# Two-layer transformer with self-attention, cross-attention and gated feed-forward

A Trainium2 kernel in Tile, and a series of changes to it. Each change is traced through the code, then its result is given.

For each of two layers and four batches the kernel runs self-attention, cross-attention and a gated feed-forward, and keeps the residual stream in the SBUF tiles `xs`. Each norm is computed on the vector and GpSimd engines, transposed to put features on partitions, and scaled on its way into a tile `hT` or inside it; column `a * 128 + t * 32 + r` of `hT` is meant for token `t * 128 + a * 32 + r`. Attention scores and values go through eight PSUM banks that `Pace` hands out, and the heads are gathered through DRAM before `project` adds them to `xs`. Small steps wait in chains, each a deque run from its front, and are issued between the matmuls of the running unit. Semaphores follow from the tracked accesses to tiles, while `stage`, `hn_used` and `may_overwrite` guard the order in which steps are issued.

## The inputs

The reference program's inputs, by name, type and shape:

~~~text
x: float32 [4, 512, 320]
ctx_768: float32 [4, 1601, 192]
L0_xattn_n1_g: float32 [320]
L0_xattn_n1_b: float32 [320]
L0_xattn_q1: float32 [320, 320]
L0_xattn_k1: float32 [320, 320]
L0_xattn_v1: float32 [320, 320]
L0_xattn_o1_w: float32 [320, 320]
L0_xattn_o1_b: float32 [320]
L0_xattn_n2_g: float32 [320]
L0_xattn_n2_b: float32 [320]
L0_xattn_q2: float32 [320, 320]
L0_xattn_k2: float32 [192, 320]
L0_xattn_v2: float32 [192, 320]
L0_xattn_o2_w: float32 [320, 320]
L0_xattn_o2_b: float32 [320]
L0_xattn_n3_g: float32 [320]
L0_xattn_n3_b: float32 [320]
L0_xattn_ff_w1: float32 [320, 2560]
L0_xattn_ff_b1: float32 [2560]
L0_xattn_ff_w2: float32 [1280, 320]
L0_xattn_ff_b2: float32 [320]
L1_xattn_n1_g: float32 [320]
L1_xattn_n1_b: float32 [320]
L1_xattn_q1: float32 [320, 320]
L1_xattn_k1: float32 [320, 320]
L1_xattn_v1: float32 [320, 320]
L1_xattn_o1_w: float32 [320, 320]
L1_xattn_o1_b: float32 [320]
L1_xattn_n2_g: float32 [320]
L1_xattn_n2_b: float32 [320]
L1_xattn_q2: float32 [320, 320]
L1_xattn_k2: float32 [192, 320]
L1_xattn_v2: float32 [192, 320]
L1_xattn_o2_w: float32 [320, 320]
L1_xattn_o2_b: float32 [320]
L1_xattn_n3_g: float32 [320]
L1_xattn_n3_b: float32 [320]
L1_xattn_ff_w1: float32 [320, 2560]
L1_xattn_ff_b1: float32 [2560]
L1_xattn_ff_w2: float32 [1280, 320]
L1_xattn_ff_b2: float32 [320]
~~~

## The kernel

This version passes the check below. Parts that the changes do not touch are left out, as marked.

~~~python
from collections import deque
from contextlib import ExitStack
import concourse.bass as bass
import concourse.tile as tile
from concourse import mybir
from concourse.masks import make_identity
from concourse._compat import with_exitstack
F32 = mybir.dt.float32
F32R = mybir.dt.float32r
I32 = mybir.dt.int32
AF = mybir.ActivationFunctionType
ALU = mybir.AluOpType
AX = mybir.AxisListType
PSUM = bass.MemoryType.PSUM
B, N, D = 4, 512, 320
S2, CTX = 1601, 192
H, DH = 20, 16
FF = 4 * D
L = 2
EPS = 1e-5
P = 128
NQ = N // P
W = N // 2
G, HG = 5, 4
GD = HG * DH
SLOT = 32
GT = GD // SLOT
VW = DH + 1
NC2 = (S2 + P - 1) // P
DK = [(0, 0, 112), (1, 112, 112), (2, 224, 96)]
CK = [(0, 0, 96), (1, 96, 96)]
KB = CTX // 32
QT = (NC2 - 1) * 32
TAIL = S2 - 4 * QT
PIECE = 140
HALF = (QT + 32) // 2
NHC = FF // P
AHEAD = 8
PARTS = [(0, 2 * HG), (2 * HG, H)]
FK = [(0, 0, P), (1, P, P)]
REST = D - 2 * P
NAMES = (
    "n1_g n1_b q1 k1 v1 o1_w o1_b n2_g n2_b q2 k2 v2 o2_w o2_b n3_g n3_b ff_w1 ff_b1 ff_w2 ff_b2"
).split()
class Pace:
    def __init__(self):
# ... lines 47 to 52 left out
        self.opens = {}
    def first(self):
        i = min(range(8), key=lambda i: self.free[i])
        assert self.free[i] < 1e8, self.bank_of
        return i
    def give(self, i, t):
        self.bank_of = {n: k for n, k in self.bank_of.items() if k != i}
        self.bank_of[t.tensor.name] = i
        self.opens[i] = self.free[i]
        self.free[i] = 1e9
    def unread(self, t):
        b = self.bank_of[t.tensor.name]
        self.free[b] = self.ready[b]
    def see(self, r):
        i = r.ins
        kind = type(i).__name__
        banks = {self.bank_of.get(x.bass_ap.tensor.name) for x in list(i.ins) + list(i.outs) if hasattr(x, "bass_ap")}
        banks.discard(None)
        sizes = []
        for x in list(i.outs) + list(i.ins):
            if hasattr(x, "bass_ap"):
                n = 1
                for _, k in list(x.ap)[1:]:
                    n *= k
                sizes.append(n)
        if kind == "InstMatmult":
            (b,) = banks
            mode = tuple(i.tile_size or (P, P))
            if mode != self.mode:
                self.at["PE"] = max([self.at["PE"], *self.tiles.values()]) + 0.25
                self.tiles, self.mode = {}, mode
            pos = tuple(i.tile_position or (0, 0))
            self.at["PE"] = max(self.at["PE"], self.opens.get(b, 0.0) + 0.1)
            one = i.ins[0].dtype == F32R
            cost = max(sizes[0] * (1 if one else 4) / 2280, 0.06)
            self.tiles[pos] = max(self.tiles.get(pos, 0.0), self.at["PE"]) + cost
            self.ready[b] = self.tiles[pos]
            return r
        eng = "ACT" if "Activat" in str(i.engine) else "DVE"
        n = max(sizes)
        cost, more, late = (0.112 + n / 1400, 0.16, 0.1) if eng == "ACT" else (0.065 + n / 960, 0.16, 0.17)
        if eng == "DVE" and not banks:
            cost = 0.13 + n / 5900 if "Transpose" in kind else 0.18 + n / 960
        start = max([self.at[eng]] + [self.ready[b] + late for b in banks])
        self.at[eng] = start + cost
        for b in banks:
            self.free[b] = start + cost + more
        return r
def slices(n, k):
    out, at = [], 0
    for i in range(k):
        w = n // k + (i < n % k)
        out.append((at, w))
        at += w
    return out
@with_exitstack
def kernel_body(ctx: ExitStack, tc: tile.TileContext, x, context, ws, out):
    nc = tc.nc
    dma = nc.sync.dma_start
    const = ctx.enter_context(tc.tile_pool(name="const", bufs=1))
    wpool = ctx.enter_context(tc.tile_pool(name="weights", bufs=1))
    one = ctx.enter_context(tc.tile_pool(name="one", bufs=1))
    two = ctx.enter_context(tc.tile_pool(name="two", bufs=2))
    three = ctx.enter_context(tc.tile_pool(name="three", bufs=3))
    dram = ctx.enter_context(tc.tile_pool(name="dram", bufs=1, space=bass.MemoryType.DRAM))
    ps = ctx.enter_context(tc.tile_pool(name="ps", bufs=1, space=PSUM))
    pace_of = Pace()
    see = pace_of.see
    def bank(name, shape=(P, 512)):
        i = pace_of.first()
        t = ps.tile(list(shape), F32, tag=f"bank{i}", name=name)
        pace_of.give(i, t)
        return t
    ctx.enter_context(tc.manual_schedule())
    ident = const.tile([P, P], F32, name="ident")
    make_identity(nc, ident)
    mvs = [const.tile([P, 6, 2], F32, name=f"mv{i}") for i in range(2)]
    for mv in mvs:
        nc.gpsimd.memset(mv[:, NQ:], 1.0)
    columns_of = const.tile([P, NC2 * H * VW + SLOT - VW], F32, name="vals")
    nc.gpsimd.memset(columns_of, 1.0)
    vals = columns_of[:, : NC2 * H * VW].rearrange("p (c h w) -> p c h w", h=H, w=VW)
    nmax = [const.tile([P, (HG + 1) * NQ], F32, name=f"nmax{i}") for i in range(2)]
    for nm in nmax:
        nc.gpsimd.memset(nm[:, HG * NQ :], 0.0)
    kbuf = [const.tile([P, 4 * QT + P], F32, name=f"kT{i}") for i in range(4)]
    qbuf = [const.tile([P, 2, 2, N // 2], F32, name=f"q{i}") for i in range(5)]
    mrows = [const.tile([P, N], F32, name=f"m{i}") for i in range(2)]
    for m in mrows:
        nc.gpsimd.memset(m, 0.0)
    units_of = const.tile([P, P], F32, name="units")
# ... lines 144 to 147 left out
    xrows = [const.tile([P, NQ * D + W3 - D], F32, name=f"x{b}") for b in range(B)]
# ... lines 149 to 152 left out
    def load_x(b):
        src = x[b].rearrange("(c p) d -> p c d", p=P)
        def part(t):
            dma(out=xs[b][:, t], in_=src[:, t])
            loaded[b] = clock["round"] if t == NQ - 1 else 1 << 30
        return [lambda t=t: part(t) for t in range(NQ)]
    wself = wpool.tile([P, 9 * D], F32, name="wself")
    wq1, wk1, wv1 = (wself[:, i * 3 * D : (i + 1) * 3 * D].rearrange("p (k d) -> p k d", d=D) for i in range(3))
    wo = wpool.tile([P, 3, D], F32, name="wo")
    w1 = wpool.tile([P, 2, 2 * FF], F32, name="w1")
# ... lines 163 to 167 left out
    w1r = wpool.tile([P, FF], F32, name="w1r")
    w2 = wpool.tile([P, NHC, D], F32, name="w2")
# ... lines 170 to 177 left out
    own = const.tile([P, 7, N], F32, name="pr")
# ... lines 179 to 185 left out
    def half_place():
        these = outs[at_place["kind"]]
        these.rotate(1)
        return these[0]
    def place():
        these = places[at_place["kind"]]
        at_place["i"] = (at_place["i"] + 1) % len(these)
        return these[at_place["i"]]
    b1 = wpool.tile([P, 2 * NHC], F32, name="b1")
    brow = [wpool.tile([P, D], F32, name=f"brow{i}") for i in range(2)]
    lng = [wpool.tile([P, 3], F32, name=f"lng{i}") for i in range(3)]
    lnb = [wpool.tile([P, 3], F32, name=f"lnb{i}") for i in range(3)]
    loads = deque()
    def now(fs):
        for f in fs:
            f()
    def load_rows(t, w, chunks):
        return [lambda k=k, at=at, n=n: dma(out=t[:n, k, :], in_=w[at : at + n, :]) for k, at, n in chunks]
    def load_columns(t, v, chunks):
        with nc.allow_non_contiguous_dma(reason="a vector's elements go to partitions"):
            for k, at, n in chunks:
                dma(out=t[:n, k : k + 1], in_=v[at : at + n].rearrange("(p o) -> p o", o=1))
    def load_row(t, v):
        dma(out=t, in_=v.rearrange("(o d) -> o d", o=1).to_broadcast([P, D]))
    def load_bias(l, i):
        if i > 2:
            l, i = l + 1, i - 3
        if l < L:
            load_row(brow[(3 * l + i) % 2], ws[l][("o1_b", "o2_b", "ff_b2")[i]])
    def load_norm(l, i):
        for t, v in ((lng[i], ws[l][f"n{i + 1}_g"]), (lnb[i], ws[l][f"n{i + 1}_b"])):
            load_columns(t, v, FK if i == 2 else DK)
            if i == 2:
                for half in range(2):
                    load_columns(t[half * REST :], v, [(2, 2 * P, REST)])
    def load_self(l):
        return [lambda: load_norm(l, 0)] + [
            f for t, n in ((wq1, "q1"), (wk1, "k1"), (wv1, "v1")) for f in load_rows(t, ws[l][n], DK)
        ]
    def load_out(l, name):
        return load_rows(wo, ws[l][name], DK)
    def load_cross(l):
        def quarter(t, n, i):
            dma(out=t[i * 32 : (i + 1) * 32], in_=ws[l][n].rearrange("(k p) d -> p k d", p=32))
# ... lines 230 to 235 left out
    def load_ff(l):
        def small():
            load_norm(l, 2)
            with nc.allow_non_contiguous_dma(reason="a vector's elements go to partitions"):
                dma(out=b1, in_=ws[l]["ff_b1"].rearrange("(c p) -> p c", p=P))
        return [small]
    def load_first(l):
        def last_rows(half):
            dma(
                out=w1r[half * REST : (half + 1) * REST, :],
                in_=ws[l]["ff_w1"][2 * P :, half * FF : (half + 1) * FF],
            )
# ... lines 248 to 311 left out
    ALIKE = ("project", "early", "proj", "values")
    LIGHT = 0.01
    stage = [0] * B
    start = {"on": True}
    def step_bank(shape, name):
        return bank(name, shape)
    def warm(n):
        ps = step_bank([P, 512], "wps")
        for _ in range(n):
            see(nc.tensor.matmul(ps[:, : 4 * P], lhsT=ident, rhs=fill, start=True, stop=True))
        pace_of.unread(ps)
    def yes():
        return True
    def add(chain, cost, f, due, ready=yes, soon=yes):
        chains[chain].append((cost if isinstance(cost, tuple) else (cost,), due, ready, soon, f))
    def late_by(n):
        if clock["tiles"] is None or sum(chains[n][0][0]) < 0.1:
            return 0
        return 0 if (n in ALIKE) == clock["tiles"] else 3
# ... lines 331 to 337 left out
    def run(chain):
        costs, _, ready, _, f = chains[chain].popleft()
        assert ready(), chain
        f()
        clock["credit"] -= sum(costs)
# ... lines 343 to 354 left out
    def next_cost():
        name = pick()
        return None if name is None else sum(chains[name][0][0])
    def tick():
        clock["round"] += 1
        clock["credit"] = max(-2.0, min(4.0, clock["credit"] + pace()))
# ... lines 361 to 390 left out
    def until(test, name):
        while not test():
            assert chains[name], name
            run(name)
    def guess_root(var, a=None):
        a, h, y = (
            a if i == 0 and a is not None else two.tile([P, 3, 3], F32, tag=f"root{i}", name=f"root{i}")[:, :, :2]
            for i in range(3)
        )
        z = two.tile([P, 6], F32, tag="root3", name="root3").rearrange("p (a b) -> p a b", b=2)
# ... lines 401 to 404 left out
        ))
        see(nc.vector.tensor_scalar(y.bitcast(I32), z.bitcast(I32), -1, 0x5F3759DF, ALU.mult, ALU.add))
        eng = nc.vector if start["on"] else nc.gpsimd
        eng.tensor_scalar(h, a, -0.5, None, ALU.mult)
        return h, y, z
    def better_root(h, y, z):
        eng = nc.vector if start["on"] else nc.gpsimd
        eng.tensor_tensor(z, y, y, ALU.mult)
        eng.tensor_tensor(z, z, h, ALU.mult)
        if start["on"]:
            eng.scalar_tensor_tensor(y, z, 1.5, y, ALU.add, ALU.mult)
            return
        eng.tensor_scalar(z, z, 1.5, None, ALU.add)
        eng.tensor_tensor(y, y, z, ALU.mult)
    hn_used = []
    readers = []
    def may_overwrite():
        return len(readers) < 2 or readers[-2]()
    def add_norm(l, b, i, put, done, due):
        xb = xs[b]
        s = {}
        def stats(t):
            if t == 0:
                hn_used.append(b)
                mvs.reverse()
                s["mv"] = mvs[0]
            if t == 0:
                s["plain"] = start["on"]
            if s["plain"]:
                st = three.tile([P, 6], F32, tag="st6", name="st6")
                see(nc.vector.bn_stats(st, xb[:, t, :]))
                see(nc.vector.bn_aggr(s["mv"][:, t, :], st))
                return
            if t == 0:
                s["st"] = two.tile([P, NQ, 6], F32, tag="st24", name="st24")
            see(nc.vector.bn_stats(s["st"][:, t, :], xb[:, t, :]))
        def join():
            s["round"] = -1
            if s["plain"]:
                return
            st, mv = s["st"], s["mv"]
            apart = two.tile([P, NQ], F32, tag="apart", name="apart")
            mean, var = mv[:, :NQ, 0], mv[:, :NQ, 1]
            nc.gpsimd.tensor_tensor(apart, st[:, :, 1], st[:, :, 4], ALU.subtract)
            nc.gpsimd.tensor_tensor(mean, st[:, :, 1], st[:, :, 4], ALU.add)
            nc.gpsimd.tensor_tensor(var, st[:, :, 2], st[:, :, 5], ALU.add)
            nc.gpsimd.tensor_tensor(apart, apart, apart, ALU.mult)
            nc.gpsimd.tensor_scalar(mean, mean, 0.5, None, ALU.mult)
            nc.gpsimd.tensor_scalar(apart, apart, 0.25, None, ALU.mult)
            nc.gpsimd.tensor_scalar(var, var, 1.0 / D, None, ALU.mult)
            nc.gpsimd.tensor_tensor(var, var, apart, ALU.add)
            s["a"] = two.tile([P, 3, 3], F32, tag="root0", name="root0")[:, :, :2]
            nc.gpsimd.tensor_scalar(s["a"], mv[:, :, 1], EPS, None, ALU.add)
            s["round"] = clock["round"]
        def root(step):
            if step == 0:
                s["root"] = guess_root(s["mv"][:, :, 1]) if s["plain"] else guess_root(None, s["a"])
                s["rstd"] = [s["root"][1][:, t // 2, t % 2 : t % 2 + 1] for t in range(NQ)]
            for _ in range(step + 1):
                better_root(*s["root"])
            s["round"] = clock["round"]
        first = i < 2 and b == 0 or i == 0 and (b == 1 or l == 0)
        groups_of = DK if i < 2 else FK + [(2, 2 * P, REST)]
        def normalise(t):
            if t == 0:
                s["turned"] = one.tile([P, 11 * NQ * SLOT], F32, tag="hn", name="hn")
            if first:
                to = s["turned"][:, t * D : (t + 1) * D]
            else:
                s["row"] = one.tile([P, D], F32, tag="row", name="row")
                to = s["row"]
            see(nc.vector.tensor_scalar(
                to, xb[:, t, :], s["mv"][:, t, 0:1], s["rstd"][t], ALU.subtract, ALU.mult,
            ))
            if first and not start["on"]:
                nc.gpsimd.tensor_tensor(xb[:, t, :], xb[:, t, :], brow[(3 * l + i) % 2], ALU.add)
            s["round"] = clock["round"]
        def turn_squares(t):
            blocks = s["turned"].rearrange("p (b t r) -> p b t r", t=NQ, r=SLOT)
            for k, at, n in groups_of:
                nb = (n + SLOT - 1) // SLOT
                see(nc.vector.transpose(
                    blocks[:, 4 * k : 4 * k + nb, t, :],
                    s["row"][:, at : at + nb * SLOT].rearrange("p (b r) -> p b r", r=SLOT),
                ))
            nc.gpsimd.tensor_tensor(xb[:, t, :], xb[:, t, :], brow[(3 * l + i) % 2], ALU.add)
            s["round"] = clock["round"]
        def send(j):
            if j == 0:
                s["hT"] = two.tile([P, 3, N], F32, tag="hT", name="hT")
                readers.append(done)
            nk = sum(n > j * SLOT for _, _, n in groups_of)
            for a in range(P // SLOT):
                rows = slice(a * SLOT, (a + 1) * SLOT)
                to = slice(j * SLOT, (j + 1) * SLOT)
                blocks = s["turned"].rearrange("p (b w) -> p b w", w=P)
                dma(out=s["hT"][to, :nk, a * P : (a + 1) * P], in_=blocks[rows, j : j + 4 * nk - 3 : 4, :])
                if i == 2 and j < 2:
                    to = slice(REST + j * SLOT, REST + (j + 1) * SLOT)
                    dma(out=s["hT"][to, 2, a * P : (a + 1) * P], in_=blocks[rows, 8 + j, :])
            if j == 3:
                hn_used.pop()
            s["round"] = clock["round"]
        def scale(k, n):
            n += REST if n == REST else 0
            hT = s["hT"][:n, k, :]
            see(nc.scalar.activation(hT, hT, AF.Identity, bias=lnb[i][:n, k : k + 1], scale=lng[i][:n, k : k + 1]))
            if k == 2:
                put(s["hT"])
        def turn(k, at, n):
            if k == 0:
                s["hT"] = two.tile([P, 3, N], F32, tag="hT", name="hT")
                readers.append(done)
            ps = step_bank([P, N], "hps")
            tokens = ps.rearrange("p (a t r) -> p t a r", t=NQ, r=SLOT)
            for t in range(NQ):
                see(nc.tensor.transpose(tokens[:n, t], s["turned"][:, t * D + at : t * D + at + n], ident))
            if k == 1 and start["on"]:
                see(nc.vector.tensor_scalar(
                    s["hT"][:n, k, :], ps[:n, :],
                    lng[i][:n, k : k + 1], lnb[i][:n, k : k + 1], ALU.mult, ALU.add,
                ))
            else:
                see(nc.scalar.activation(
                    s["hT"][:n, k, :], ps[:n, :], AF.Identity,
                    bias=lnb[i][:n, k : k + 1], scale=lng[i][:n, k : k + 1],
                ))
            if k == 2:
                hn_used.pop()
                put(s["hT"])
        for t in range(NQ):
            add(
                "norm", LIGHT, lambda t=t: stats(t), due - 28 + t,
                (lambda: stage[b] == 3 * l + i and not hn_used and b in loaded) if t == 0 else yes,
                (lambda: b == 0 or clock["round"] >= loaded[b] + 5) if t == 0 else yes,
            )
        add("norm", 0.0, join, due - 24)
        for step in range(2):
            add(
                "norm", 0.0 if step else LIGHT, lambda step=step: root(step), due - 24 + step, yes,
                lambda: clock["round"] > s["round"],
            )
        for t in range(NQ):
            add(
                "norm", LIGHT, lambda t=t: normalise(t), due - 20 + t, yes,
                (lambda: clock["round"] >= s["round"] + 1) if t == 0 else yes,
            )
            if not first:
                add("norm", LIGHT, lambda t=t: turn_squares(t), due - 20 + t)
        if first:
            for k, at, n in groups_of:
                add(
                    "norm", 0.58, lambda k=k, at=at, n=n: turn(k, at, n), due - 6 + 2 * k,
                    may_overwrite if k == 0 else yes, lambda: clock["round"] >= s["round"] + 1,
                )
            return
        for j in range(0, 4, 2):
            add(
                "norm", 0.0, lambda j=j: (send(j), send(j + 1)), due - 15 + j,
                may_overwrite if j == 0 else yes,
                lambda j=j: clock["round"] >= s["round"] + (1 if j == 0 else 0),
            )
        rest = 6 if i < 2 else 20 if b == 0 else 4
        for order, (k, _, n) in enumerate(groups_of):
            add(
                "norm", LIGHT, lambda k=k, n=n: scale(k, n), due - 6 + 2 * order, yes,
                lambda: clock["round"] >= s["round"] + rest,
            )
    CGRP = [(c0, min(2, NC2 - c0)) for c0 in range(0, NC2, 2)]
    ctx_in = {}
    def load_context(b, i):
        c0, n = CGRP[i]
        t = ctx_room[i % 2]
        rows = min(S2, (c0 + n) * P) - c0 * P
        full = rows // P
        if full:
            dma(
                out=t[:, :full, :],
                in_=context[b, c0 * P : (c0 + full) * P, :].rearrange("(c p) d -> p c d", p=P),
            )
        if rows % P:
            see(nc.vector.memset(t[rows % P // SLOT * SLOT :, full, :], 0.0))
            dma(out=t[: rows % P, full, :], in_=context[b, (c0 + full) * P : S2, :])
        ctx_in[b, i] = t, clock["round"]
    saved = [dram.tile([P, KB, QT + 32], F32, name=f"ctxT{b}") for b in range(B)]
    saved_tail = [dram.tile([CK[0][2], 2, TAIL], F32, name=f"tail{b}") for b in range(B)]
    outs_of = [dram.tile([G, P, N], F32, name=f"outs{b}") for b in range(B)]
    one_over = [dram.tile([H, N], F32, name=f"over{b}") for b in range(B)]
    def add_context(l, b, put, due, free):
        s = {}
        def tiles():
            s["cT"] = one.tile([P, KB, QT + 32], F32, tag="ctxT", name="ctxT")
            s["tail"] = one.tile([CK[0][2], 2, TAIL], F32, tag="tail", name="tail")
        def later(n):
            return lambda: clock["round"] >= s["round"] + n
        def load(k):
            if k == 0:
                tiles()
                dma(out=s["tail"], in_=saved_tail[b])
            dma(out=s["cT"][:, k : k + 2, :], in_=saved[b][:, k : k + 2, :])
            s["round"] = clock["round"]
        def save(k):
            dma(out=saved[b][:, k, :], in_=s["cT"][:, k, :])
            s["round"] = clock["round"]
        if l:
            for k in range(0, KB, 2):
                add("context", 0.0, lambda k=k: load(k), due - 14 + k, free if k == 0 else yes, later(2) if k else yes)
            add("context", 0.0, lambda: put(s), due - 2, yes, later(4))
            return
        def turn(i):
            if i == 0:
                tiles()
            c0, n = CGRP[i]
            t, _ = ctx_in.pop((b, i))
            for c in range(n):
                at = (c0 + c) * 32
                see(nc.vector.transpose(s["cT"][:, :, at : at + 32], t[:, c, :]))
            if i + 2 < len(CGRP):
                load_context(b, i + 2)
            if i + 1 == len(CGRP):
                s["last"] = t
        def tail():
            ps = step_bank([P, 2, P], "cps")
            for k, at, w in CK:
                see(nc.tensor.transpose(ps[:w, k, :TAIL], s["last"][:TAIL, 0, at : at + w], ident[:TAIL, :TAIL]))
            w = CK[0][2]
            see(nc.scalar.copy(s["tail"], ps[:w, :, :TAIL]))
            s["round"] = clock["round"]
            put(s)
        for i in range(len(CGRP)):
            add(
                "context", LIGHT, lambda i=i: turn(i), due - 2 * (len(CGRP) - i), free if i == 0 else yes,
                lambda i=i: clock["round"] >= ctx_in[b, i][1] + 4,
            )
        add("context", 0.3, tail, due)
        add("context", 0.0, lambda: dma(out=saved_tail[b], in_=s["tail"]), due, yes, later(2))
        for k in range(KB):
            add("context", 0.0, lambda k=k: save(k), due, yes, later(2))
    def lead(u):
        if u.i == 0:
            return 0
        return units[u.i - (AHEAD - 1 if u.early else 2 if u.m == 0 else 1)].start
    def tiles_of(n):
        return [(f, min(SLOT, n - f)) for f in range(0, n, SLOT)]
    held = {"open": 0}
    def split(x, high):
        eng = nc.vector if start["on"] else nc.gpsimd
        eng.tensor_scalar(high.bitcast(F32R), x, 1.0, None, ALU.mult)
        eng.tensor_tensor(x, x, high, ALU.subtract)
    def rows_of(t, s):
        return t.rearrange("(r s) n -> s r n", s=2)[s]
# ... lines 656 to 658 left out
    def room(kind):
        n = asked[kind] - 2
        return n < 0 or len(sent[kind]) > n and clock["round"] >= sent[kind][n] + 3
    def empty(kind, left):
        while len(groups[kind]) > left:
            g = groups[kind].popleft()
            while g:
                g.popleft()()
    def stages(kind="stage"):
# ... lines 668 to 674 left out
        else:
            t = two.tile([P, 2, N // 2], F32, tag="stage", name="stage")
# ... lines 677 to 680 left out
        def last():
            done()
            sent[kind].append(clock["round"])
            for u in us:
                setattr(u, name, -9 if start["on"] else clock["round"])
# ... lines 686 to 693 left out
    def ready_at(r):
        return lambda: clock["slots"] > 0 and clock["round"] >= r
    def add_proj(u):
# ... lines 697 to 714 left out
            def free():
                return last is None or last.made["kv" if last.cross else "k"] == G and last.vmade[1] == last.nch
            if u.cross and not u.early:
                add_context(u.l, u.b, lambda s: u.own.update(kv=s["cT"], tail=s["tail"]), keys_due - 3 * apart - 2, free)
            def hold_context():
                until(lambda: "kv" in u.own, "context")
                u.kvT = u.own["kv"]
            def hold():
                until(lambda: "h" in u.own, "norm")
                u.hT = u.own["h"]
                if not u.cross:
                    u.kvT = u.own["h"]
# ... lines 727 to 731 left out
        made = {}
        def queries(part):
            w = N // 2 // parts
            at = [i * (N // 2) + part * w for i in range(2)]
# ... lines 736 to 778 left out
            def move(i):
                queue = (nc.sync, nc.scalar)[i] if start["on"] else nc.sync
                queue.dma_start(
                    out=u.kT[:, u.k0 + i * w : u.k0 + (i + 1) * w],
                    in_=both[i * GD : (i + 1) * GD],
                )
# ... lines 785 to 834 left out
        def unread():
            return u.n < 4 or u.early or attn[u.n - 4].scored == attn[u.n - 4].nch
        def free():
            return all(v.other is None or v.other.scored == v.other.nch for v in mates or [u])
        def add_queries():
            if u.g == 0 and u.cross:
                add(chain, 0.0, hold, due - 4, yes, lambda: "h" in u.own)
            for part in range(parts):
                add(chain, (0.05 + 0.427 / parts,) * 3, lambda part=part: queries(part), units[u.i - 4].start if u.early else due - 2, unread)
# ... lines 844 to 897 left out
            def free(c, user=user):
                return u.kvT is not None and (user is None or user.valued > min(c, user.nch - 1))
# ... lines 900 to 909 left out
    def max_pairs(u):
# ... lines 911 to 915 left out
        u.pm = two.tile([P, NQ, HG, ns], F32, tag="pm", name="pm") if ns > 1 else None
# ... lines 917 to 934 left out
            def reduce():
                for j, ps in zip(heads, pss):
                    see(nc.vector.tensor_reduce(to[:, j : j + 1], ps, AX.X, ALU.max, negate=(ns == 1)))
# ... lines 938 to 949 left out
            def reduce():
                for j, ps in zip(heads, pss):
                    see(nc.vector.tensor_reduce(
                        u.pm[:, :, j, full], ps[:, : NQ * w].rearrange("p (t w) -> p t w", w=w), AX.X, ALU.max
                    ))
# ... lines 955 to 963 left out
    def max_reduce(u):
        if u.pm is not None:
            see(nc.vector.tensor_reduce(
                u.nm.rearrange("p (j t) -> p t j", t=NQ), u.pm, AX.X, ALU.max, negate=True
            ))
    def max_end(u):
        room = two.tile([P, SLOT + 2 * NQ], F32, tag="nm2", name="nm2")
        both = room[:, :SLOT]
        turned = two.tile([P, SLOT], F32, tag="turned", name="turned")
        high, low = (both.rearrange("p (j e t) -> p e j t", j=HG, e=2)[:, e] for e in range(2))
        nm = u.nm.rearrange("p (j t) -> p j t", t=NQ)
        apart = room.rearrange("p (j e t) -> p e j t", j=HG + 1, e=2)[:, 0]
        see(nc.vector.tensor_scalar(apart.bitcast(F32R), u.nmax, 1.0, None, ALU.mult))
        see(nc.vector.tensor_tensor(low, nm, high, ALU.subtract))
        see(nc.vector.transpose(turned, both))
        to = u.mrow.rearrange("(n s) (t i r) -> s i n t r", s=DH, t=NQ, r=SLOT)[0]
        for i in range(P // SLOT):
            queue = (nc.sync, nc.scalar)[i % 2] if start["on"] else nc.sync
            queue.dma_start(out=to[i], in_=turned[i * SLOT : (i + 1) * SLOT, :])
    def add_finish(u):
        now = clock["round"]
        def turn():
            dma(out=outs_of[u.b][u.g], in_=u.o)
            if u.g == G - 1:
                divide()
        def divide():
            s = {"round": clock["round"]}
            room = one.tile([P, N], F32, tag="oturn", name="oturn")
            w = N // 4
            rows = outs_of[u.b].rearrange("g (j s) n -> (g j) s n", s=SLOT)
            def then(n, f, cost=0.0, ready=yes):
                def g():
                    f()
                    s["round"] = clock["round"]
                add("over", cost, g, now - 20, ready, lambda: clock["round"] >= s["round"] + n)
            def load(k, at, n):
                if k == 0:
                    held["open"] += 1
                    s["aT"] = one.tile([P, 3, N], F32, tag="aT", name="aT")
                dma(out=s["aT"][:n, k, :], in_=rows[at // DH : (at + n) // DH, :DH, :])
            def times(k, n):
                nc.gpsimd.tensor_tensor(s["aT"][:n, k, :], s["aT"][:n, k, :], room[:n], ALU.mult)
            def spread(k, at, n):
                dma(
                    out=room[:n],
                    in_=one_over[u.b][at // DH : (at + n) // DH].rearrange("h (o n) -> h o n", o=1).to_broadcast(
                        [n // DH, DH, N]
                    ),
                )
            each = one_over[u.b].rearrange("h (q w) -> (h q) w", w=w)
            then(3, lambda: dma(out=room[: 4 * H, :w], in_=rows[:, DH, :].rearrange("h (q w) -> h q w", w=w)))
            for k, at, n in DK:
                then(1, lambda k=k, at=at, n=n: load(k, at, n), 0.0, (lambda: not held["open"]) if k == 0 else yes)
                if k == 0:
                    then(2, lambda: see(nc.vector.reciprocal(room[: 4 * H, :w], room[: 4 * H, :w])), LIGHT)
                    then(1, lambda: dma(out=each, in_=room[: 4 * H, :w]))
            for k, at, n in DK:
                then(3 if k == 0 else 1, lambda k=k, at=at, n=n: spread(k, at, n))
                then(2, lambda k=k, n=n: times(k, n))
            then(1, lambda: end(s["aT"]))
        def project(aT, t, part):
            cols = slice(part * D // 2, (part + 1) * D // 2)
            ps = step_bank([P, 512], "ops")
            for k, at, n in DK:
                for f, m in tiles_of(P):
                    see(nc.tensor.matmul(
                        ps[f : f + m, : D // 2],
                        lhsT=aT[:n, k, NQ * f + t * SLOT : NQ * f + t * SLOT + m],
                        rhs=wo[:n, k, cols],
                        start=(k == 0),
                        stop=(k == 2),
                    ))
            see(nc.vector.tensor_tensor(xs[u.b][:, t, cols], ps[:, : D // 2], xs[u.b][:, t, cols], ALU.add))
        def end(aT):
            now = clock["round"]
            apart = (u.nch, u.nch // 2) if u.m < B * G - 1 else (1, 0)
            for t in range(NQ):
                for part in range(2):
                    add(
                        "project", (0.317,) * 3, lambda t=t, part=part: project(aT, t, part),
                        now + 6 + apart[0] * t + apart[1] * part, yes, lambda: clock["round"] >= now + 3,
                    )
            add("project", 0.0, done, now + 6 + u.nch * NQ)
        def done():
            held["open"] -= 1
            after(u)
        add("divide", 0.0, turn, now - 20, yes, lambda: clock["round"] >= now + 3)
    late = []
    def flush():
        for f in late:
            f()
        late.clear()
    def round_of(scores, maxima, turn=False):
        todo = [f() for f in scores] + [f() for f in maxima]
        order = []
        for k, (passes, _) in enumerate(todo):
            at = 2 if turn and k >= len(scores) else 0
            for f in passes:
                order.append((at, k, len(order), f))
                at += 1 if len(passes) == 8 or len(passes) == 5 and f is not passes[-1] else 2
        for *_, f in sorted(order, key=lambda x: x[:3]):
            f()
        for _, then in todo:
            then()
    def main(u, give, nxt):
# ... lines 1069 to 1071 left out
        def score(n, j):
            h, cs = u.parts[n]
            r = min(P, u.nkeys - cs[0] * P)
            rows = slice(j * SLOT, (j + 1) * SLOT)
            st = bank("st")
            if h is None:
                rhs = [u.q[rows, :, e] for e in range(2)]
                less = u.mrow[rows, :]
                to = [st[:r, :]]
                whole = st[:r, :]
            else:
                rhs = [u.q[rows, h, e] for e in range(2)]
                less = u.mrow[rows, h * W : (h + 1) * W].rearrange("p (o n) -> p o n", o=1).to_broadcast([SLOT, 2, W])
                to = [st[:r, i * W : (i + 1) * W] for i in range(2)]
                whole = st[:r, :].rearrange("p (o n) -> p o n", o=2)
            def product(e, i):
                at = u.k0 + u.cols[cs[i]]
                see(nc.tensor.matmul(
                    to[i], lhsT=u.kT[rows, at : at + r].bitcast(F32R), rhs=rhs[e].bitcast(F32R), start=(e == 0 and i == 0), stop=False
                ))
            def less_maximum():
                see(nc.tensor.matmul(
                    whole,
                    lhsT=units_of[rows, :r].bitcast(F32R),
# ... lines 1096 to 1099 left out
            def exponential():
                p = place()
                see(nc.scalar.activation(p[:r], st[:r], AF.Exp))
                pr[n, j] = p
            return [lambda e=e, i=i: product(e, i) for e in range(2) for i in range(len(cs))] + [less_maximum], exponential
        last = nxt is None or nxt.kind == "ff"
        def values(n):
            h, cs = u.parts[n]
# ... lines 1108 to 1113 left out
            for i, c in enumerate(cs):
                for j in range(HG):
                    head = (c * H + u.g * HG + j) * VW
                    see(nc.tensor.matmul(
                        ps[j * SLOT : (j + 1) * SLOT, :w],
                        lhsT=columns_of[:r, head : head + SLOT],
# ... lines 1120 to 1127 left out
            if n == 0:
                u.o = three.tile([P, N], F32, tag="o", name="o")
            to, ps = u.o[:, at : at + w], ps[:, :w]
            if cs[0] == 0:
                see((nc.vector.tensor_copy if last else nc.scalar.copy)(to, ps))
            elif last:
                see(nc.vector.tensor_tensor(to, ps, to, ALU.add))
            else:
                vo = place() if h is None else half_place()
                see(nc.scalar.copy(vo, ps))
                nc.gpsimd.tensor_tensor(to, to, vo, ALU.add)
            if n == len(u.parts) - 1:
                add_finish(u)
        for c in range(u.nch):
            extra = []
            if last:
# ... lines 1144 to 1155 left out
            flush()
            late.append(lambda c=c: values(c))
            steps(None, 1 if extra or c == u.nch - 1 else 3)
            for i, e in enumerate(extra[1:]):
                if i and next_cost() is not None:
                    run(pick())
                round_of([], e)
            if not last and c == u.nch - 3:
                max_reduce(nxt)
                max_end(nxt)
            if loads:
                loads.popleft()()
    ff_read = []
    norms = deque(u for u in units if u.g == 0)
    def add_norms(i):
        while norms and norms[0].i <= i + ((2 if norms[0].b else 4) if norms[0].kind == "ff" else AHEAD + 1 if norms[0].early else 6):
            u = norms.popleft()
            if u.kind == "ff":
                add_norm(u.l, u.b, 2, lambda t, u=u: setattr(u, "hT", t), lambda u=u: u in ff_read, u.start - (4 if u.b else 50))
            else:
                def done(u=u):
                    return u.made["q"] == G and (u.cross or u.made["k"] == G and u.vmade[1] == u.nch)
                due = lead(u) - 10
                add_norm(u.l, u.b, int(u.cross), lambda t, u=u: u.own.update(h=t), done, due)
    def ff_main(u, give, nxt):
        done = 0
        def beside(room, n):
            nonlocal done
            if room:
                for extra in give(done, True)[1]:
                    round_of([], extra)
            done += n
            if done == u.steps - 1 and nxt is not None and nxt.kind != "ff":
                max_reduce(nxt)
                max_end(nxt)
            steps(True)
            for _ in range(n - 1):
                steps(False)
        hc = one.tile([P, 5, N], F32, tag="ctxT", name="hid")
        hid = [hc[:, i, :] for i in range(5)]
        def full(c, pss, ahead):
            for i, ps in enumerate(pss):
                for k, at, n in FK:
                    see(nc.tensor.matmul(
                        ps,
                        lhsT=w1[:, k, i * FF + c * P : i * FF + (c + 1) * P],
                        rhs=u.hT[:, k, :].rearrange("p (a t r) -> p t a r", t=NQ, r=SLOT),
                        start=ahead and k == 0,
                        stop=not ahead and k == 1,
                    ))
        def rests(c, pss, ahead):
            for e in range(2):
                for i, ps in enumerate(pss[e]):
                    rows = slice(i * REST, (i + 1) * REST)
                    see(nc.tensor.matmul(
                        ps,
                        lhsT=w1r[rows, (c + e) * P : (c + e + 1) * P],
                        rhs=u.hT[rows, 2, :].rearrange("p (a t r) -> p t a r", t=NQ, r=SLOT),
                        start=ahead,
                        stop=not ahead,
                    ))
        def gate(c, pss):
            gl = mine[5 + c % 2]
            see(nc.scalar.activation(gl, pss[1], AF.Gelu, bias=b1[:, NHC + c : NHC + c + 1]))
            if c >= len(hid):
                hid.append(mine[c - 5])
            see(nc.vector.scalar_tensor_tensor(hid[c], pss[0], b1[:, c : c + 1], gl, ALU.add, ALU.mult))
        def banks():
            return [[bank("fps"), bank("fps")] for e in range(2)]
        pss = None
        for c in range(0, NHC, 2):
# ... lines 1227 to 1230 left out
            for e in range(2):
                if e or ahead:
                    beside(ahead and not e, 2)
                full(c + e, pss[e], not ahead)
# ... lines 1235 to 1240 left out
            for e in range(2):
                gate(c + e, these[e])
        ff_read.append(u)
        for t in range(NQ):
            ps = bank("yps")
            for c in range(NHC):
                see(nc.tensor.matmul(
                    ps[:, :D],
                    lhsT=hid[c][:, t * P : (t + 1) * P],
# ... lines 1250 to 1254 left out
            if u.l == L - 1:
                dma(out=out[u.b, t * P : (t + 1) * P, :], in_=xs[u.b][:, t, :])
            beside(True, 1)
        after(u)
    EARLY = 7
    def before(u):
        if u.kind == "cross" and u.g == 1 and u.b + 1 < B or u.kind == "self" and u.m == EARLY - 2:
            b = u.b + 1 if u.cross else 0
            if u.l == 0:
                load_context(b, 0)
                load_context(b, 1)
        if u.kind == "ff" and u.b == 0 and u.l + 1 < L:
            loads.extend(load_self(u.l + 1))
        if u.kind == "cross" and u.m == B * G - 1:
            loads.extend(load_first(u.l))
        if u.kind == "self" and u.m == EARLY:
            add_context(u.l, 0, lambda s: units[u.i - u.m + B * G].own.update(kv=s["cT"], tail=s["tail"]), u.start + 36, yes)
    def after(u):
        stage[u.b] += 1
# ... lines 1274 to 1283 left out
    def left(v):
        return sum(map(len, v.pairs))
    def at_hand(v):
        return not (v.qwhen is None or v.kwhen is None) and clock["round"] >= max(v.qwhen, v.kwhen) + 3
    def at_once(v):
        chain = "early" if v.early else "proj"
        until(lambda: v.q is not None and v.keyed, chain)
        for group in v.slots:
            while group:
                group.popleft()()
# ... lines 1294 to 1393 left out
_INS = ["x", "ctx_768"] + [f"L{l}_xattn_{n}" for l in range(L) for n in NAMES]
def kernel(**inputs):
# ... lines 1396 to 1402 left out
    for name in _INS:
        a = _np.ascontiguousarray(inputs[name])
        arrays[f"in_{name}_dram"] = a
        args[name] = nc.dram_tensor(
            f"in_{name}_dram", a.shape, _mybir.dt.from_np(a.dtype), kind="ExternalInput"
        ).ap()
    y = nc.dram_tensor("out_0_dram", (B, N, D), F32, kind="ExternalOutput").ap()
# ... lines 1410 to 1415 left out
~~~

## The check

Each version is built for the chip and then run in the instruction-level simulator with its race detector on. The run must end, and the outputs must be finite and agree with the reference within bounds. A version can fail by a data race (a PSUM bank conflict among them), a semaphore race, a deadlock, NaN or inf, wrong values, a read of memory that it has not written, or a refusal by the build. The simulator fills memory that was never written with NaN and refuses most reads of bytes that still belong to an earlier tile. Tile gives a tile its slot at its first write; tiles of one tag take their slots in the order in which the code first writes them, while other ready work may be reordered; a deadlock over slots is found when the kernel is built.

## Change 1, to the kernel above

~~~diff
--- before.py
+++ after.py
@@ -463,7 +463,7 @@
             for _ in range(step + 1):
                 better_root(*s["root"])
             s["round"] = clock["round"]
-        first = i < 2 and b == 0 or i == 0 and (b == 1 or l == 0)
+        first = not (i == 2 and b == 1 or i == 0 and b == 0 and l > 0)
         groups_of = DK if i < 2 else FK + [(2, 2 * P, REST)]
         def normalise(t):
             if t == 0:
@@ -489,21 +489,24 @@
                 ))
             nc.gpsimd.tensor_tensor(xb[:, t, :], xb[:, t, :], brow[(3 * l + i) % 2], ALU.add)
             s["round"] = clock["round"]
-        def send(j):
-            if j == 0:
-                s["hT"] = two.tile([P, 3, N], F32, tag="hT", name="hT")
-                readers.append(done)
-            nk = sum(n > j * SLOT for _, _, n in groups_of)
+        def send():
+            to = columns[b].rearrange("b p a w -> a p b w")
+            blocks = s["turned"].rearrange("p (b w) -> p b w", w=P)
+            nb = 11 if i < 2 else 10
             for a in range(P // SLOT):
-                rows = slice(a * SLOT, (a + 1) * SLOT)
-                to = slice(j * SLOT, (j + 1) * SLOT)
-                blocks = s["turned"].rearrange("p (b w) -> p b w", w=P)
-                dma(out=s["hT"][to, :nk, a * P : (a + 1) * P], in_=blocks[rows, j : j + 4 * nk - 3 : 4, :])
-                if i == 2 and j < 2:
-                    to = slice(REST + j * SLOT, REST + (j + 1) * SLOT)
-                    dma(out=s["hT"][to, 2, a * P : (a + 1) * P], in_=blocks[rows, 8 + j, :])
-            if j == 3:
-                hn_used.pop()
+                dma(out=to[a, :, :nb, :], in_=blocks[a * SLOT : (a + 1) * SLOT, :nb, :])
+            hn_used.pop()
+            s["round"] = clock["round"]
+        def receive():
+            s["hT"] = two.tile([P, 3, N], F32, tag="hT", name="hT")
+            readers.append(done)
+            rows = columns[b].rearrange("b p a w -> (b p) (a w)")
+            dma(out=s["hT"][:, :2, :], in_=rows[: 2 * P].rearrange("(k p) w -> p k w", p=P))
+            if i < 2:
+                dma(out=s["hT"][: 3 * SLOT, 2, :], in_=rows[2 * P : 2 * P + 3 * SLOT])
+            else:
+                for to in range(0, 2 * REST, REST):
+                    dma(out=s["hT"][to : to + REST, 2, :], in_=rows[2 * P : 2 * P + REST])
             s["round"] = clock["round"]
         def scale(k, n):
             n += REST if n == REST else 0
@@ -558,17 +561,12 @@
                     may_overwrite if k == 0 else yes, lambda: clock["round"] >= s["round"] + 1,
                 )
             return
-        for j in range(0, 4, 2):
-            add(
-                "norm", 0.0, lambda j=j: (send(j), send(j + 1)), due - 15 + j,
-                may_overwrite if j == 0 else yes,
-                lambda j=j: clock["round"] >= s["round"] + (1 if j == 0 else 0),
-            )
-        rest = 6 if i < 2 else 20 if b == 0 else 4
+        add("norm", 0.0, send, due - 15, yes, lambda: clock["round"] >= s["round"] + 1)
+        add("norm", 0.0, receive, due - 14, may_overwrite, lambda: clock["round"] >= s["round"] + 2)
         for order, (k, _, n) in enumerate(groups_of):
             add(
                 "norm", LIGHT, lambda k=k, n=n: scale(k, n), due - 6 + 2 * order, yes,
-                lambda: clock["round"] >= s["round"] + rest,
+                lambda: clock["round"] >= s["round"] + 3,
             )
     CGRP = [(c0, min(2, NC2 - c0)) for c0 in range(0, NC2, 2)]
     ctx_in = {}
@@ -589,6 +587,7 @@
     saved = [dram.tile([P, KB, QT + 32], F32, name=f"ctxT{b}") for b in range(B)]
     saved_tail = [dram.tile([CK[0][2], 2, TAIL], F32, name=f"tail{b}") for b in range(B)]
     outs_of = [dram.tile([G, P, N], F32, name=f"outs{b}") for b in range(B)]
+    columns = [dram.tile([12, SLOT, P // SLOT, P], F32, name=f"columns{b}") for b in range(B)]
     one_over = [dram.tile([H, N], F32, name=f"over{b}") for b in range(B)]
     def add_context(l, b, put, due, free):
         s = {}
@@ -1168,10 +1167,10 @@
     ff_read = []
     norms = deque(u for u in units if u.g == 0)
     def add_norms(i):
-        while norms and norms[0].i <= i + ((2 if norms[0].b else 4) if norms[0].kind == "ff" else AHEAD + 1 if norms[0].early else 6):
+        while norms and norms[0].i <= i + (2 if norms[0].kind == "ff" else AHEAD + 1 if norms[0].early else 6):
             u = norms.popleft()
             if u.kind == "ff":
-                add_norm(u.l, u.b, 2, lambda t, u=u: setattr(u, "hT", t), lambda u=u: u in ff_read, u.start - (4 if u.b else 50))
+                add_norm(u.l, u.b, 2, lambda t, u=u: setattr(u, "hT", t), lambda u=u: u in ff_read, u.start - 4)
             else:
                 def done(u=u):
                     return u.made["q"] == G and (u.cross or u.made["k"] == G and u.vmade[1] == u.nch)
~~~

The change sends most norms, feed-forward ones included, through `turn`, and moves the rest through the DRAM buffer `columns` with `send` and `receive`. Two things are to be checked: whether every partition of `hT[:, 2, :]` that `rests` reads is written when `turn` serves `i == 2`, and whether `receive` reads from `columns[b]` only the blocks that `send` wrote, in their order.

For `i == 2` the new `first` is false only at `b == 1`, so the feed-forward norms of batches 0, 2 and 3 use `turn`. Their `groups_of` ends in `(2, 2 * P, REST)`, and the last call, with `n` = 64, writes `s["hT"][:n, k, :]`: partitions 0 to 63 of plane 2. `put` then hands this tile over as `u.hT`.

`rests` takes `rows = slice(i * REST, (i + 1) * REST)`, and at its second `i` reads `u.hT[rows, 2, :]` on partitions 64 to 127. The two slots of tag `hT` have by then served attention norms, whose `turn` with `DK` wrote 96 partitions of plane 2. Partitions 64 to 95 still belong to such a tile, so the read is refused. A chip would multiply those stale features into the gate half.

For `receive`, `send` stores blocks 0 to 10 when `i < 2` and 0 to 9 otherwise. `rows` is block-major, and the reads end at row 352 or 320, which are exactly 11 or 10 blocks. That place holds.

Verdict: it reads memory that it has not written, or goes out of bounds.

Result: the version read memory that it had not written, or went out of bounds.

~~~text
RuntimeError: Attempt to read data for sbuf tensor hT_24999 (id: 333) accessed memory that's potentially conflicting with
  - hT_14780 (line 519, id: 255)
~~~

## Change 2, to the kernel above

~~~diff
--- before.py
+++ after.py
@@ -463,19 +463,20 @@
             for _ in range(step + 1):
                 better_root(*s["root"])
             s["round"] = clock["round"]
-        first = i < 2 and b == 0 or i == 0 and (b == 1 or l == 0)
+        first = not (i == 2 and b == 1 or i == 0 and b == 0 and l > 0)
         groups_of = DK if i < 2 else FK + [(2, 2 * P, REST)]
         def normalise(t):
             if t == 0:
-                s["turned"] = one.tile([P, 11 * NQ * SLOT], F32, tag="hn", name="hn")
+                s["turned"] = one.tile([P, NQ * (D + REST)], F32, tag="hn", name="hn")
             if first:
-                to = s["turned"][:, t * D : (t + 1) * D]
+                to = s["turned"][:, t * (D + REST) : (t + 1) * (D + REST)]
             else:
                 s["row"] = one.tile([P, D], F32, tag="row", name="row")
                 to = s["row"]
-            see(nc.vector.tensor_scalar(
-                to, xb[:, t, :], s["mv"][:, t, 0:1], s["rstd"][t], ALU.subtract, ALU.mult,
-            ))
+            for n, m, at in ((0, D, 0), (D, REST, D - REST))[: 1 + (first and i == 2)]:
+                see(nc.vector.tensor_scalar(
+                    to[:, n : n + m], xb[:, t, at : at + m], s["mv"][:, t, 0:1], s["rstd"][t], ALU.subtract, ALU.mult,
+                ))
             if first and not start["on"]:
                 nc.gpsimd.tensor_tensor(xb[:, t, :], xb[:, t, :], brow[(3 * l + i) % 2], ALU.add)
             s["round"] = clock["round"]
@@ -489,21 +490,24 @@
                 ))
             nc.gpsimd.tensor_tensor(xb[:, t, :], xb[:, t, :], brow[(3 * l + i) % 2], ALU.add)
             s["round"] = clock["round"]
-        def send(j):
-            if j == 0:
-                s["hT"] = two.tile([P, 3, N], F32, tag="hT", name="hT")
-                readers.append(done)
-            nk = sum(n > j * SLOT for _, _, n in groups_of)
+        def send():
+            to = columns[b].rearrange("b p a w -> a p b w")
+            blocks = s["turned"].rearrange("p (b w) -> p b w", w=P)
+            nb = 11 if i < 2 else 10
             for a in range(P // SLOT):
-                rows = slice(a * SLOT, (a + 1) * SLOT)
-                to = slice(j * SLOT, (j + 1) * SLOT)
-                blocks = s["turned"].rearrange("p (b w) -> p b w", w=P)
-                dma(out=s["hT"][to, :nk, a * P : (a + 1) * P], in_=blocks[rows, j : j + 4 * nk - 3 : 4, :])
-                if i == 2 and j < 2:
-                    to = slice(REST + j * SLOT, REST + (j + 1) * SLOT)
-                    dma(out=s["hT"][to, 2, a * P : (a + 1) * P], in_=blocks[rows, 8 + j, :])
-            if j == 3:
-                hn_used.pop()
+                dma(out=to[a, :, :nb, :], in_=blocks[a * SLOT : (a + 1) * SLOT, :nb, :])
+            hn_used.pop()
+            s["round"] = clock["round"]
+        def receive():
+            s["hT"] = two.tile([P, 3, N], F32, tag="hT", name="hT")
+            readers.append(done)
+            rows = columns[b].rearrange("b p a w -> (b p) (a w)")
+            dma(out=s["hT"][:, :2, :], in_=rows[: 2 * P].rearrange("(k p) w -> p k w", p=P))
+            if i < 2:
+                dma(out=s["hT"][: 3 * SLOT, 2, :], in_=rows[2 * P : 2 * P + 3 * SLOT])
+            else:
+                for to in range(0, 2 * REST, REST):
+                    dma(out=s["hT"][to : to + REST, 2, :], in_=rows[2 * P : 2 * P + REST])
             s["round"] = clock["round"]
         def scale(k, n):
             n += REST if n == REST else 0
@@ -558,17 +562,12 @@
                     may_overwrite if k == 0 else yes, lambda: clock["round"] >= s["round"] + 1,
                 )
             return
-        for j in range(0, 4, 2):
-            add(
-                "norm", 0.0, lambda j=j: (send(j), send(j + 1)), due - 15 + j,
-                may_overwrite if j == 0 else yes,
-                lambda j=j: clock["round"] >= s["round"] + (1 if j == 0 else 0),
-            )
-        rest = 6 if i < 2 else 20 if b == 0 else 4
+        add("norm", 0.0, send, due - 15, yes, lambda: clock["round"] >= s["round"] + 1)
+        add("norm", 0.0, receive, due - 14, may_overwrite, lambda: clock["round"] >= s["round"] + 2)
         for order, (k, _, n) in enumerate(groups_of):
             add(
                 "norm", LIGHT, lambda k=k, n=n: scale(k, n), due - 6 + 2 * order, yes,
-                lambda: clock["round"] >= s["round"] + rest,
+                lambda: clock["round"] >= s["round"] + 3,
             )
     CGRP = [(c0, min(2, NC2 - c0)) for c0 in range(0, NC2, 2)]
     ctx_in = {}
@@ -589,6 +588,7 @@
     saved = [dram.tile([P, KB, QT + 32], F32, name=f"ctxT{b}") for b in range(B)]
     saved_tail = [dram.tile([CK[0][2], 2, TAIL], F32, name=f"tail{b}") for b in range(B)]
     outs_of = [dram.tile([G, P, N], F32, name=f"outs{b}") for b in range(B)]
+    columns = [dram.tile([12, SLOT, P // SLOT, P], F32, name=f"columns{b}") for b in range(B)]
     one_over = [dram.tile([H, N], F32, name=f"over{b}") for b in range(B)]
     def add_context(l, b, put, due, free):
         s = {}
@@ -1168,10 +1168,10 @@
     ff_read = []
     norms = deque(u for u in units if u.g == 0)
     def add_norms(i):
-        while norms and norms[0].i <= i + ((2 if norms[0].b else 4) if norms[0].kind == "ff" else AHEAD + 1 if norms[0].early else 6):
+        while norms and norms[0].i <= i + (2 if norms[0].kind == "ff" else AHEAD + 1 if norms[0].early else 6):
             u = norms.popleft()
             if u.kind == "ff":
-                add_norm(u.l, u.b, 2, lambda t, u=u: setattr(u, "hT", t), lambda u=u: u in ff_read, u.start - (4 if u.b else 50))
+                add_norm(u.l, u.b, 2, lambda t, u=u: setattr(u, "hT", t), lambda u=u: u in ff_read, u.start - 4)
             else:
                 def done(u=u):
                     return u.made["q"] == G and (u.cross or u.made["k"] == G and u.vmade[1] == u.nch)
~~~

The change sends most norms through `turn`, routes the others through `columns` in DRAM, and widens each token tile in `hn` to repeat the last `REST` features. Two things are to be checked: whether `turn` reads `s["turned"]` at the offsets where `normalise` writes it, and whether both halves of `hT[:, 2, :]` that `rests` reads are written for `i == 2`.

`stage = [0] * B` with the test `stage[b] == 3 * l + i` makes the first norm one with `l` and `i` both 0, and it takes `turn`. With `i < 2` the slice `[: 1 + (first and i == 2)]` keeps one triple, so `normalise` writes columns `384t` to `384t + 319` of a fresh `hn` tile. Columns 320 to 383 and 704 to 767 are among those left unwritten.

`turn` still reads from `t * D + at`. At `k == 0`, with `n` = 112, `t` = 1 reads columns 320 to 431, of which 64 were never written, and `t` = 2 reads 640 to 751, of which 48 were not. Each such column becomes a row of 128 NaN in the bank `hps`, which the activation reads through `ps[:n, :]`. On a chip the shifted columns would still be the wrong features.

The second place is also broken: at `i == 2` the last `n` stays 64, so partitions 64 to 127 of `hT[:, 2, :]` are not filled by `turn`. That norm needs `stage[b]` to reach 2, so the first fault is met first.

Verdict: it produces NaN or inf.

Result: the version produced NaN or inf.

~~~text
NonfiniteError: hps_213 has 14336 nan elements, 25%
~~~

## Change 3, to the kernel above

~~~diff
--- before.py
+++ after.py
@@ -463,19 +463,20 @@
             for _ in range(step + 1):
                 better_root(*s["root"])
             s["round"] = clock["round"]
-        first = i < 2 and b == 0 or i == 0 and (b == 1 or l == 0)
+        first = not (i == 2 and b == 1 or i == 0 and b == 0 and l > 0)
         groups_of = DK if i < 2 else FK + [(2, 2 * P, REST)]
         def normalise(t):
             if t == 0:
-                s["turned"] = one.tile([P, 11 * NQ * SLOT], F32, tag="hn", name="hn")
+                s["turned"] = one.tile([P, NQ * (D + REST)], F32, tag="hn", name="hn")
             if first:
-                to = s["turned"][:, t * D : (t + 1) * D]
+                to = s["turned"][:, t * (D + REST) : (t + 1) * (D + REST)]
             else:
                 s["row"] = one.tile([P, D], F32, tag="row", name="row")
                 to = s["row"]
-            see(nc.vector.tensor_scalar(
-                to, xb[:, t, :], s["mv"][:, t, 0:1], s["rstd"][t], ALU.subtract, ALU.mult,
-            ))
+            for n, m, at in ((0, D, 0), (D, REST, D - REST))[: 1 + (first and i == 2)]:
+                see(nc.vector.tensor_scalar(
+                    to[:, n : n + m], xb[:, t, at : at + m], s["mv"][:, t, 0:1], s["rstd"][t], ALU.subtract, ALU.mult,
+                ))
             if first and not start["on"]:
                 nc.gpsimd.tensor_tensor(xb[:, t, :], xb[:, t, :], brow[(3 * l + i) % 2], ALU.add)
             s["round"] = clock["round"]
@@ -489,21 +490,24 @@
                 ))
             nc.gpsimd.tensor_tensor(xb[:, t, :], xb[:, t, :], brow[(3 * l + i) % 2], ALU.add)
             s["round"] = clock["round"]
-        def send(j):
-            if j == 0:
-                s["hT"] = two.tile([P, 3, N], F32, tag="hT", name="hT")
-                readers.append(done)
-            nk = sum(n > j * SLOT for _, _, n in groups_of)
+        def send():
+            to = columns[b].rearrange("b p a w -> a p b w")
+            blocks = s["turned"].rearrange("p (b w) -> p b w", w=P)
+            nb = 11 if i < 2 else 10
             for a in range(P // SLOT):
-                rows = slice(a * SLOT, (a + 1) * SLOT)
-                to = slice(j * SLOT, (j + 1) * SLOT)
-                blocks = s["turned"].rearrange("p (b w) -> p b w", w=P)
-                dma(out=s["hT"][to, :nk, a * P : (a + 1) * P], in_=blocks[rows, j : j + 4 * nk - 3 : 4, :])
-                if i == 2 and j < 2:
-                    to = slice(REST + j * SLOT, REST + (j + 1) * SLOT)
-                    dma(out=s["hT"][to, 2, a * P : (a + 1) * P], in_=blocks[rows, 8 + j, :])
-            if j == 3:
-                hn_used.pop()
+                dma(out=to[a, :, :nb, :], in_=blocks[a * SLOT : (a + 1) * SLOT, :nb, :])
+            hn_used.pop()
+            s["round"] = clock["round"]
+        def receive():
+            s["hT"] = two.tile([P, 3, N], F32, tag="hT", name="hT")
+            readers.append(done)
+            rows = columns[b].rearrange("b p a w -> (b p) (a w)")
+            dma(out=s["hT"][:, :2, :], in_=rows[: 2 * P].rearrange("(k p) w -> p k w", p=P))
+            if i < 2:
+                dma(out=s["hT"][: 3 * SLOT, 2, :], in_=rows[2 * P : 2 * P + 3 * SLOT])
+            else:
+                for to in range(0, 2 * REST, REST):
+                    dma(out=s["hT"][to : to + REST, 2, :], in_=rows[2 * P : 2 * P + REST])
             s["round"] = clock["round"]
         def scale(k, n):
             n += REST if n == REST else 0
@@ -516,9 +520,10 @@
                 s["hT"] = two.tile([P, 3, N], F32, tag="hT", name="hT")
                 readers.append(done)
             ps = step_bank([P, N], "hps")
+            n += REST if n == REST else 0
             tokens = ps.rearrange("p (a t r) -> p t a r", t=NQ, r=SLOT)
             for t in range(NQ):
-                see(nc.tensor.transpose(tokens[:n, t], s["turned"][:, t * D + at : t * D + at + n], ident))
+                see(nc.tensor.transpose(tokens[:n, t], s["turned"][:, t * (D + REST) + at : t * (D + REST) + at + n], ident))
             if k == 1 and start["on"]:
                 see(nc.vector.tensor_scalar(
                     s["hT"][:n, k, :], ps[:n, :],
@@ -558,17 +563,12 @@
                     may_overwrite if k == 0 else yes, lambda: clock["round"] >= s["round"] + 1,
                 )
             return
-        for j in range(0, 4, 2):
-            add(
-                "norm", 0.0, lambda j=j: (send(j), send(j + 1)), due - 15 + j,
-                may_overwrite if j == 0 else yes,
-                lambda j=j: clock["round"] >= s["round"] + (1 if j == 0 else 0),
-            )
-        rest = 6 if i < 2 else 20 if b == 0 else 4
+        add("norm", 0.0, send, due - 15, yes, lambda: clock["round"] >= s["round"] + 1)
+        add("norm", 0.0, receive, due - 14, may_overwrite, lambda: clock["round"] >= s["round"] + 2)
         for order, (k, _, n) in enumerate(groups_of):
             add(
                 "norm", LIGHT, lambda k=k, n=n: scale(k, n), due - 6 + 2 * order, yes,
-                lambda: clock["round"] >= s["round"] + rest,
+                lambda: clock["round"] >= s["round"] + 3,
             )
     CGRP = [(c0, min(2, NC2 - c0)) for c0 in range(0, NC2, 2)]
     ctx_in = {}
@@ -589,6 +589,7 @@
     saved = [dram.tile([P, KB, QT + 32], F32, name=f"ctxT{b}") for b in range(B)]
     saved_tail = [dram.tile([CK[0][2], 2, TAIL], F32, name=f"tail{b}") for b in range(B)]
     outs_of = [dram.tile([G, P, N], F32, name=f"outs{b}") for b in range(B)]
+    columns = [dram.tile([12, SLOT, P // SLOT, P], F32, name=f"columns{b}") for b in range(B)]
     one_over = [dram.tile([H, N], F32, name=f"over{b}") for b in range(B)]
     def add_context(l, b, put, due, free):
         s = {}
@@ -1168,10 +1169,10 @@
     ff_read = []
     norms = deque(u for u in units if u.g == 0)
     def add_norms(i):
-        while norms and norms[0].i <= i + ((2 if norms[0].b else 4) if norms[0].kind == "ff" else AHEAD + 1 if norms[0].early else 6):
+        while norms and norms[0].i <= i + (2 if norms[0].kind == "ff" else AHEAD + 1 if norms[0].early else 6):
             u = norms.popleft()
             if u.kind == "ff":
-                add_norm(u.l, u.b, 2, lambda t, u=u: setattr(u, "hT", t), lambda u=u: u in ff_read, u.start - (4 if u.b else 50))
+                add_norm(u.l, u.b, 2, lambda t, u=u: setattr(u, "hT", t), lambda u=u: u in ff_read, u.start - 4)
             else:
                 def done(u=u):
                     return u.made["q"] == G and (u.cross or u.made["k"] == G and u.vmade[1] == u.nch)
~~~

The change sends most norms through `turn`, with the last `REST` features repeated in `hn` for the feed-forward, and routes the others through `columns` in DRAM. Two things are to be checked: whether `normalise` and `turn` agree on offsets and fill both halves of `hT[:, 2, :]` for `i == 2`, and whether `receive` reads from `columns[b]` only blocks that `send` wrote.

`normalise` starts token tile `t` at column `t * (D + REST)`, which is `384t`, and `turn` reads from `t * (D + REST) + at`. For `i < 2` the groups read columns 0–111, 112–223 and 224–319 of a tile, all inside the 320 written. For `i == 2` the triple `(D, REST, D - REST)` repeats features 256–319 in columns 320–383. `n += REST if n == REST else 0` makes the last group 128 wide, so it reads 256–383 and writes all 128 partitions of `hT[:, 2, :]`. `load_norm` fills `lng[2]` and `lnb[2]` on both halves too, so `rests` finds the same 64 features twice.

`turn_squares` fills 4 + 4 + 3 blocks with `DK` and 4 + 4 + 2 for the feed-forward, matching `nb` of 11 and 10. `send` stores them block-major in `columns[b]`, with columns ordered `a`, then `t`, then `r`, as `tokens` orders them. `receive` reads 256 rows and then 96 or 64, which is 11 or 10 blocks. `columns[b]` is a tracked tile, so these reads wait for the writes, and `may_overwrite` now guards `receive`, the step that first writes the new `hT` tile on this path.

Verdict: it passes the check.

Result: the version passed the check.

## Change 4, on top of change 3

~~~diff
--- before.py
+++ after.py
@@ -1200,7 +1200,7 @@
                     see(nc.tensor.matmul(
                         ps,
                         lhsT=w1[:, k, i * FF + c * P : i * FF + (c + 1) * P],
-                        rhs=u.hT[:, k, :].rearrange("p (a t r) -> p t a r", t=NQ, r=SLOT),
+                        rhs=u.hT[:, k, :],
                         start=ahead and k == 0,
                         stop=not ahead and k == 1,
                     ))
@@ -1211,7 +1211,7 @@
                     see(nc.tensor.matmul(
                         ps,
                         lhsT=w1r[rows, (c + e) * P : (c + e + 1) * P],
-                        rhs=u.hT[rows, 2, :].rearrange("p (a t r) -> p t a r", t=NQ, r=SLOT),
+                        rhs=u.hT[rows, 2, :],
                         start=ahead,
                         stop=not ahead,
                     ))
~~~

The change makes `full` and `rests` stream the columns of `u.hT` in stored order instead of through the `p t a r` rearrangement. Two things are to be checked: whether columns `t * P` to `(t + 1) * P` of `hid[c]` hold the tokens of `xs[u.b][:, t, :]`, and whether `full` and `rests` add the same token into each column of a shared bank.

`u.hT` stores token `t * 128 + a * 32 + r` at column `a * 128 + t * 32 + r`, as `tokens` in `turn` and the `"b p a w"` layout of `columns` both set it. The removed `rearrange("p (a t r) -> p t a r", t=NQ, r=SLOT)` streamed these columns in token order. Now column `t * 128 + a * 32 + r` of each bank, and of `hid[c]` after `gate`, holds token `a * 128 + t * 32 + r`.

The second product still takes `lhsT=hid[c][:, t * P : (t + 1) * P]` for token tile `t`, whose residual `xs[u.b][:, t, :]` goes, in the last layer, to `out[u.b, t * P : (t + 1) * P, :]`. Only the blocks with `a == t`, 4 of 16, meet their own token. The other 384 tokens of a batch get another token's feed-forward result, in both layers.

`full` and `rests` were changed alike, so both add the same stored column into each column of a shared bank, and every sum belongs to one token. That place holds; the sums are finite but go to the wrong rows, so the output is wrong.

Verdict: it gives wrong values.

Result: the version gave wrong values.

~~~text
output 0 (4, 512, 320): relative error 7.052e-01 (under 2e-2 is asked for); farthest at (2, 118, 109): -1.876469373703003 for 6.617032527923584
~~~
